# A change to a kernel

A Trainium2 kernel in Tile for eight cores. Each change is traced through the code before it is run; then its result is given, and at the end why.

## The inputs

From the reference program:

~~~python
kernel_name = 'mk_sandwich_d1_jaxref_r2_1d4a45'
~~~

The reference program's inputs, by name, type and shape, before any split over the cores:

~~~text
L0_attn_x: bfloat16 [2, 8192, 512]
L0_attn_W_zf: bfloat16 [512, 256]
L0_attn_b_zf: bfloat16 [256]
L0_attn_W_hf: bfloat16 [512, 256]
L0_attn_b_hf: bfloat16 [256]
L0_attn_W_zs: bfloat16 [512, 256]
L0_attn_b_zs: bfloat16 [256]
L0_attn_W_hs: bfloat16 [512, 256]
L0_attn_b_hs: bfloat16 [256]
L0_attn_W_g: bfloat16 [512, 512]
L0_attn_b_g: bfloat16 [512]
L0_ffn_weight: bfloat16 [512, 512]
~~~

## The kernel

This version passes the check below.

~~~python
import numpy as np
from concourse import bass, mybir
from concourse.libnrt import PhysicalAddress, get_dma_mask_from_physical, logical_to_physical_core_id
BF = mybir.dt.bfloat16
HF = mybir.dt.float16
F32 = mybir.dt.float32
ET = mybir.EngineType
ALU = mybir.AluOpType
ACTF = mybir.ActivationFunctionType
AX = mybir.AxisListType
D = 512
TB = 1024
PIECES = [(2 * p, 2 * p + 2) for p in range(8)]
def input_shard_spec():
    return {"L0_attn_x": (None, ("core_a", "core_b", "hbm"), None)}
def _hadamard():
    h = np.array([[1.0]], dtype=np.float32)
    while h.shape[0] < D:
        h = np.block([[h, h], [h, -h]])
    h[:, 0] = 0.0
    return h
A_ON_ACT = (0, 0, 1, 1)
PAIRED = (1, 1)
XN_ON_ACT = (1, 3)
NU, NV = 2, 2
STEP = 4.0
WEIGHT = {"DVE": 3.0}
PD = ("Pool", "DVE")
TT256, TT512 = (0.681, 0.335), (1.107, 0.335)
def token_rows(rows, t, split):
    if not split:
        return rows[t * 128:(t + 2) * 128, :].rearrange("(h p) d -> p h d", p=128)
    c0 = t // 4 * 512
    return rows[c0:c0 + 512, :].rearrange("(h p e) d -> e p h d", h=2, e=2)[1 - t % 4 // 2]
class Buf:
    def __init__(self, pool, shape, dt, tag, bufs):
        self.pool, self.shape, self.dt, self.tag, self.bufs = pool, shape, dt, tag, bufs
        self.users, self.tile = [], None
    @property
    def t(self):
        if self.tile is None:
            self.tile = self.pool.tile(list(self.shape), self.dt, name=self.tag, tag=self.tag, bufs=self.bufs)
        return self.tile
class Op:
    def __init__(self, n, eng, dur, fn, prio, lag):
        self.n, self.fn, self.prio, self.lag = n, fn, prio, lag
        self.where = list(zip(eng, dur)) if isinstance(eng, tuple) else [(eng, dur)]
        self.eng, self.dur = min(self.where, key=lambda w: w[1])
        self.deps, self.bufs, self.end, self.due = set(), [], None, 1e3
class Plan:
    def __init__(self):
        self.ops, self.writer, self.readers, self.bias = [], {}, {}, 0.0
    def op(self, eng, dur, fn, r=(), w=(), lag=0.0):
        o = Op(len(self.ops), eng, dur, fn, len(self.ops) + self.bias, lag)
        for k in r:
            if k in self.writer:
                o.deps.add(self.writer[k])
        for k in w:
            if k in self.writer:
                o.deps.add(self.writer[k])
            o.deps |= set(self.readers.get(k, ()))
        for k in r:
            self.readers.setdefault(k, []).append(o)
        for k in w:
            self.writer[k] = o
            self.readers[k] = []
        for b in {k[0] for k in (*r, *w) if isinstance(k, tuple) and isinstance(k[0], Buf)}:
            if not b.users or b.users[-1] is not o:
                b.users.append(o)
                o.bufs.append(b)
        o.deps.discard(o)
        self.ops.append(o)
        return o
    @staticmethod
    def hop(a, b):
        if a == b:
            return 0.13 if a in ("DVE", "Pool", "ACT") else 0.0
        return 0.2
    def rank(self):
        late = {o: o.due for o in self.ops}
        for o in reversed(self.ops):
            for d in o.deps:
                late[d] = min(late[d], late[o] - d.dur - self.hop(d.eng, o.eng) - d.lag)
        for o in self.ops:
            o.prio = late[o]
    def order(self):
        self.rank()
        free_at, held, out = {}, {}, []
        slots = {}
        todo = list(self.ops)
        left = {b: len(b.users) for o in todo for b in o.bufs}
        while todo:
            cand = []
            for o in todo:
                if any(d.end is None for d in o.deps):
                    continue
                tb = 0.0
                for b in o.bufs:
                    if b not in held:
                        fr = slots.setdefault(b.tag, [0.0] * b.bufs)
                        if not fr:
                            tb = None
                            break
                        tb = max(tb, min(fr))
                if tb is None:
                    continue
                best = None
                for eng, dur in o.where:
                    t = max([tb, free_at.get(eng, 0.0)] + [d.end + self.hop(d.eng, eng) + d.lag for d in o.deps])
                    if best is None or t + dur * WEIGHT.get(eng, 1.0) < best[0]:
                        best = (t + dur * WEIGHT.get(eng, 1.0), t, eng, dur)
                cand.append((best[1], o, best[2], best[3]))
            t0 = min(c[0] for c in cand)
            first = min((c for c in cand if c[0] <= t0 + 0.05), key=lambda c: c[1].prio)
            t, o, o.eng, o.dur = min((c for c in cand if c[2] == first[2] and c[0] <= first[0] + 0.05), key=lambda c: c[1].prio)
            for b in o.bufs:
                if b not in held:
                    fr = slots[b.tag]
                    fr.remove(min(fr))
                    held[b] = 0.0
            o.start, o.end = t, t + o.dur
            free_at[o.eng] = o.end
            for b in o.bufs:
                held[b] = max(held[b], o.end + 0.15)
                left[b] -= 1
                if not left[b]:
                    slots[b.tag].append(held[b])
            todo.remove(o)
            out.append(o)
        out.sort(key=lambda o: (o.start, o.n))
        return out
class Kernel:
    def __init__(self, tc, ins, out):
        self.tc, self.nc, self.ins, self.out = tc, tc.nc, ins, out
        self.plan = Plan()
    def op(self, *a, **k):
        return self.plan.op(*a, **k)
    def buf(self, pool, shape, dt, tag, bufs):
        return Buf(pool, shape, dt, tag, bufs)
    def small(self, tag, n=2, bufs=5):
        return Buf(self.wp, (128, n), F32, tag, bufs)
    def load(self):
        nc, ins, cp = self.nc, self.ins, self.cp
        import ml_dtypes
        x = ins["L0_attn_x"]
        self.x = [cp.tile([128, 8, D], BF, name=f"x{b}") for b in range(2)]
        self.wz = cp.tile([128, 4, D], BF, name="wz")
        self.wh = cp.tile([128, 4, D], BF, name="wh")
        self.wg = cp.tile([128, 4, D], BF, name="wg")
        self.had = cp.tile([128, 4, D], HF, name="had")
        self.wraw = cp.tile([128, 4, D], BF, name="wraw")
        self.idb = cp.tile([128, 128], BF, name="idb")
        self.idh = cp.tile([128, 128], HF, name="idh")
        self.idf = cp.tile([128, 128], F32, name="idf")
        self.bz = cp.tile([128, 4], BF, name="bz")
        self.bh = cp.tile([128, 4], BF, name="bh")
        self.bg = cp.tile([128, 4], BF, name="bg")
        self.nhalf = cp.tile([128, 8], F32, name="nhalf")
        warm = cp.tile([128, 1], F32, name="warm")
        nc.gpsimd.memset(self.nhalf[:], -0.5)
        nc.scalar.activation(out=warm[:], in_=self.nhalf[:, 0:1], func=ACTF.Sigmoid)
        eye = np.eye(128, dtype=np.float32)
        idb_d = nc.inline_tensor(eye.astype(ml_dtypes.bfloat16), "eye_bf16")
        idh_d = nc.inline_tensor(eye.astype(np.float16), "eye_fp16")
        idf_d = nc.inline_tensor(eye, "eye_fp32")
        had_d = nc.inline_tensor(_hadamard().astype(np.float16), "hadamard512")
        self.clock = 2.0
        cold = cp.tile([128, D], BF, name="cold")
        nc.vector.memset(cold[:], 0.0)
        wu = self.pm.tile([128, D], F32, name="wu", tag="v", bufs=NV)
        for k in range(16):
            nc.tensor.matmul(wu[:], lhsT=cold[:, 0:128], rhs=cold[:], start=True, stop=True)
        def ld(eng, keys, dur, dst, src):
            eng.dma_start(out=dst, in_=src)
            self.clock += dur
            self.op("LD%d" % len(self.plan.ops), self.clock, None, w=keys)
        def ldx(b, t0, t1):
            for t in range(t0, t1, 2):
                ld(nc.sync, [("x", b, t), ("x", b, t + 1)], 0.78, self.x[b][:, t:t + 2, :], token_rows(x[b], t, PAIRED[b]))
        def wload(eng, dst, name, key, dur=0.79):
            ld(eng, [key], dur, dst, ins[name][:, :].rearrange("(k p) f -> p k f", p=128))
        def bias(dst, names, key):
            for i, n in enumerate(names):
                w = 4 // len(names)
                ld(nc.scalar, [(key, i)], 0.12, dst[:, w * i:w * i + w], ins[n][:].rearrange("(f p) -> p f", p=128))
        ldx(0, 0, 2)
        ld(nc.scalar, ["idh"], 0.18, self.idh[:], idh_d[:, :])
        ldx(0, 2, 4)
        wload(nc.scalar, self.wz[:, :, 0:256], "L0_attn_W_zf", ("wz", 0))
        wload(nc.sync, self.wh[:, :, 0:256], "L0_attn_W_hf", ("wh", 0))
        bias(self.bz, ("L0_attn_b_zf", "L0_attn_b_zs"), "bz")
        bias(self.bh, ("L0_attn_b_hf", "L0_attn_b_hs"), "bh")
        wload(nc.sync, self.wz[:, :, 256:512], "L0_attn_W_zs", ("wz", 1))
        wload(nc.sync, self.wh[:, :, 256:512], "L0_attn_W_hs", ("wh", 1))
        ldx(0, 4, 8)
        ldx(1, 0, 4)
        ldx(1, 4, 8)
        ld(nc.sync, ["idf"], 0.25, self.idf[:], idf_d[:, :])
        bias(self.bg, ("L0_attn_b_g",), "bg")
        wload(nc.sync, self.wraw[:], "L0_ffn_weight", "wraw", 1.6)
        wload(nc.sync, self.wg[:], "L0_attn_W_g", "wg", 1.6)
        ld(nc.sync, ["idb"], 0.18, self.idb[:], idb_d[:, :])
        ld(nc.sync, ["had"], 1.6, self.had[:], had_d[:, :].rearrange("(k p) f -> p k f", p=128))
    def prep_nbz(self):
        self.nbz = self.cp.tile([128, 4], F32, name="nbz")
        self.op("Pool", 0.18, lambda: self.nc.gpsimd.tensor_scalar(
            out=self.nbz[:], in0=self.bz[:], scalar1=-1.0, scalar2=None, op0=ALU.mult), r=[("bz", 0), ("bz", 1)], w=["nbz"])
    def prep_wq(self):
        nc, raw, op = self.nc, self.wraw, self.op
        sc, th, nth = (self.cp.tile([128, 4], F32, name=n) for n in ("sc", "th", "nth"))
        self.wq = self.cp.tile([128, 4, D], BF, name="wq")
        for o in range(4):
            j = self.buf(self.wp, (128, D), BF, "junk", 3)
            op("ACT", 0.613, lambda j=j, o=o: nc.scalar.activation(out=j.t[:], in_=raw[:, o, :], func=ACTF.Abs, accum_out=sc[:, o:o + 1]),
               r=["wraw"], w=[(j, 0), ("sc", o)])
        op("Pool", 0.18, lambda: nc.gpsimd.tensor_scalar(out=sc[:], in0=sc[:], scalar1=1.0 / D, scalar2=1e-5, op0=ALU.mult, op1=ALU.max),
           r=[("sc", o) for o in range(4)], w=["scs"])
        op("Pool", 0.18, lambda: nc.gpsimd.tensor_scalar(out=th[:], in0=sc[:], scalar1=0.5, scalar2=None, op0=ALU.mult), r=["scs"], w=["th"])
        op("Pool", 0.18, lambda: nc.gpsimd.tensor_scalar(out=nth[:], in0=sc[:], scalar1=-0.5, scalar2=None, op0=ALU.mult), r=["scs"], w=["nth"])
        q = self.buf(self.tp, (128, 4, D), BF, "s4", 3)
        for o in range(4):
            neg = self.buf(self.wp, (128, D), BF, "wneg", 2)
            op("DVE", 0.323, lambda o=o, neg=neg: nc.vector.tensor_scalar(
                out=neg.t[:], in0=raw[:, o, :], scalar1=nth[:, o:o + 1], scalar2=sc[:, o:o + 1], op0=ALU.is_lt, op1=ALU.mult),
               r=["nth", "scs", "wraw"], w=[(neg, 0)])
            op("DVE", 0.323, lambda o=o: nc.vector.tensor_scalar(
                out=q.t[:, o, :], in0=raw[:, o, :], scalar1=th[:, o:o + 1], scalar2=sc[:, o:o + 1], op0=ALU.is_gt, op1=ALU.mult),
               r=["th", "scs", "wraw"], w=[(q, o)])
            op(PD, TT512, lambda e, o=o, neg=neg: e.tensor_tensor(
                out=q.t[:, o, :], in0=q.t[:, o, :], in1=neg.t[:], op=ALU.subtract), r=[(neg, 0)], w=[(q, o)])
        for i in range(4):
            ps = self.buf(self.pt, (128, 4, 128), BF, "pq", 1)
            def flip(i=i, ps=ps):
                for o in range(4):
                    nc.tensor.transpose(ps.t[:, o, :], q.t[:, o, i * 128:(i + 1) * 128], self.idb[:])
            op("PE", 0.27, flip, r=["idb"] + [(q, o) for o in range(4)], w=[(ps, 0)])
            m = self.small("wqm", 1, 2)
            j = self.buf(self.wp, (128, D), BF, "junk", 3)
            op("ACT", 0.571, lambda j=j, ps=ps, m=m: nc.scalar.activation(
                out=j.t[:], in_=ps.t[:].rearrange("p a b -> p (a b)"), func=ACTF.Copy, accum_out=m.t[:]), r=[(ps, 0)], w=[(j, 0), (m, 0)])
            op("Pool", 0.18, lambda m=m: nc.gpsimd.tensor_scalar(out=m.t[:], in0=m.t[:], scalar1=-1.0 / D, scalar2=None, op0=ALU.mult),
               w=[(m, 0)])
            op("ACT", 0.571, lambda i=i, ps=ps, m=m: nc.scalar.activation(
                out=self.wq[:, i, :], in_=ps.t[:].rearrange("p a b -> p (a b)"), func=ACTF.Identity, bias=m.t[:], scale=1.0),
               r=[(ps, 0), (m, 0)], w=[("wq", i)])
    def p1_group(self, b, cg):
        nc, op = self.nc, self.op
        xt, t0 = self.x[b], cg * 4
        st = self.buf(self.wp, (128, 4, 6), F32, "st1", 2)
        mv = self.buf(self.wp, (128, 4, 2), F32, "mv1", 2)
        rs, nm = self.small("rs1", 4, 2), self.small("nm1", 4, 2)
        for t in range(4):
            op("DVE", 0.602, lambda t=t: nc.vector.bn_stats(out=st.t[:, t, :], in_=xt[:, t0 + t, :]), r=[("x", b, t0 + t)], w=[(st, t)])
            op("DVE", 0.075, lambda t=t: nc.vector.bn_aggr(out=mv.t[:, t, :], in_=st.t[:, t, :]), r=[(st, t)], w=[(mv, t)])
        xT = self.buf(self.tp, (128, 4, 512), HF, "xT", 2)
        for h in range(2):
            hs = slice(2 * h, 2 * h + 2)
            op("Pool", 0.18, lambda hs=hs: nc.gpsimd.tensor_scalar(out=rs.t[:, hs], in0=mv.t[:, hs, 1], scalar1=1e-5, scalar2=None, op0=ALU.add),
               r=[(mv, 2 * h), (mv, 2 * h + 1)], w=[(rs, h)])
            op("Pool", 0.664, lambda hs=hs: nc.gpsimd.tensor_tensor(out=rs.t[:, hs], in0=rs.t[:, hs], in1=self.nhalf[:, 0:2], op=ALU.pow),
               w=[(rs, h)])
            if {2 * h, 2 * h + 1} & set(XN_ON_ACT):
                op("DVE", 0.07, lambda hs=hs: nc.vector.scalar_tensor_tensor(
                    out=nm.t[:, hs], in0=mv.t[:, hs, 0], scalar=-1.0, in1=rs.t[:, hs], op0=ALU.mult, op1=ALU.mult),
                   r=[(mv, 2 * h), (mv, 2 * h + 1), (rs, h)], w=[(nm, h)])
            ps = self.buf(self.pt, (128, 4, 2, 128), HF, ("po", "py")[h], 1)
            for i in range(2):
                t = 2 * h + i
                xn = self.buf(self.wp, (128, D), HF, "xn", 3)
                if t in XN_ON_ACT:
                    op("ACT", 0.707, lambda t=t, xn=xn: nc.scalar.activation(
                        out=xn.t[:], in_=xt[:, t0 + t, :], func=ACTF.Identity, scale=rs.t[:, t:t + 1], bias=nm.t[:, t:t + 1]),
                       r=[("x", b, t0 + t), (nm, h), (rs, h)], w=[(xn, 0)])
                else:
                    op("DVE", 0.323, lambda t=t, xn=xn: nc.vector.tensor_scalar(
                        out=xn.t[:], in0=xt[:, t0 + t, :], scalar1=mv.t[:, t, 0:1], scalar2=rs.t[:, t:t + 1], op0=ALU.subtract, op1=ALU.mult),
                       r=[("x", b, t0 + t), (mv, t), (rs, h)], w=[(xn, 0)])
                def flip(xn=xn, ps=ps, i=i):
                    for k in range(4):
                        nc.tensor.transpose(ps.t[:, k, i, :], xn.t[:, k * 128:(k + 1) * 128], self.idh[:])
                op("PE", 0.27, flip, r=["idh", (xn, 0)], w=[(ps, i)])
            op("ACT", 0.904, lambda ps=ps, h=h: nc.scalar.activation(
                out=xT.t[:, :, h * 256:(h + 1) * 256], in_=ps.t[:].rearrange("p a b c -> p a (b c)"), func=ACTF.Copy),
               r=[(ps, 0), (ps, 1)], w=[(xT, h)])
        cols = slice(cg * 512, (cg + 1) * 512)
        c0 = cg * 512
        pr = self.buf(self.tp, (128, 4, 128 if PAIRED[b] else 256), F32, f"pr{b}", 1)
        grp = self.grp[b]
        for f in range(4):
            fs = slice(f * 128, (f + 1) * 128)
            a, bb = self.a[b][f], self.bb[b][f]
            ka, kb = ("a", b, f, cg), ("b", b, f, cg)
            def mm(ps, w, fs=fs):
                for k in range(4):
                    nc.tensor.matmul(ps.t[:], lhsT=w[:, k, fs], rhs=xT.t[:, k, :], start=(k == 0), stop=(k == 3))
            pz = self.buf(self.pm, (128, 512), F32, "u", NU)
            ph = self.buf(self.pm, (128, 512), F32, "v", NV)
            z = self.buf(self.wp, (128, 512), F32, "z", 2)
            op("PE", 1.06, lambda mm=mm, pz=pz: mm(pz, self.wz), r=[("wz", f // 2), (xT, 0), (xT, 1)], w=[(pz, 0)])
            op("ACT", 0.571, lambda pz=pz, z=z, f=f: nc.scalar.activation(
                out=z.t[:], in_=pz.t[:], func=ACTF.Sigmoid, bias=self.bz[:, f:f + 1], scale=1.0),
               r=[("bz", f // 2), (pz, 0)], w=[(z, 0)])
            op("PE", 1.06, lambda mm=mm, ph=ph: mm(ph, self.wh), r=[("wh", f // 2), (xT, 0), (xT, 1)], w=[(ph, 0)])
            if A_ON_ACT[2 * b + cg]:
                op("ACT", 0.571, lambda pz=pz, a=a, f=f: nc.scalar.activation(
                    out=a[:, cols], in_=pz.t[:], func=ACTF.Sigmoid, bias=self.nbz[:, f:f + 1], scale=-1.0),
                   r=["nbz", (pz, 0)], w=[ka])
            else:
                op("Pool", 0.577, lambda z=z, a=a: nc.gpsimd.tensor_scalar(
                    out=a[:, cols], in0=z.t[:], scalar1=-1.0, scalar2=1.0, op0=ALU.mult, op1=ALU.add), r=[(z, 0)], w=[ka])
            op("DVE", 0.663, lambda ph=ph, z=z, bb=bb, f=f: nc.vector.scalar_tensor_tensor(
                out=bb[:, cols], in0=ph.t[:], scalar=self.bh[:, f:f + 1], in1=z.t[:], op0=ALU.add, op1=ALU.mult),
               r=[("bh", f // 2), (ph, 0), (z, 0)], w=[kb])
            ao, ae, bo, be = a[:, c0:c0 + 256], a[:, c0 + 256:c0 + 512], bb[:, c0:c0 + 256], bb[:, c0 + 256:c0 + 512]
            if PAIRED[b]:
                pb = self.buf(self.tp, (128, 256), F32, "pb", 2)
                op(PD, TT256, lambda e, pb=pb, ao=ao, be=be: e.tensor_tensor(out=pb.t[:], in0=be, in1=ao, op=ALU.mult),
                   r=[ka, kb], w=[(pb, 0)])
                op(PD, TT256, lambda e, ao=ao, ae=ae: e.tensor_tensor(out=ao, in0=ao, in1=ae, op=ALU.mult), w=[ka])
                op(PD, TT256, lambda e, pb=pb, bo=bo: e.tensor_tensor(out=bo, in0=pb.t[:], in1=bo, op=ALU.add),
                   r=[(pb, 0)], w=[kb])
                op(PD, (0.42, 0.2), lambda e, f=f, a=a: e.tensor_tensor(
                    out=pr.t[:, f, :], in0=a[:, c0:c0 + 128], in1=a[:, c0 + 128:c0 + 256], op=ALU.mult), r=[ka], w=[(pr, f)])
                jk = self.buf(self.tp, (128, 256), F32, "jk", 2)
                op("DVE", 0.58, lambda jk=jk, ao=ao, bo=bo: nc.vector.tensor_tensor_scan(
                    out=jk.t[:], data0=ao, data1=bo, initial=0.0, op0=ALU.mult, op1=ALU.add), r=[ka, kb], w=[(jk, 0)])
            else:
                op("Pool", 0.681, lambda f=f, ao=ao, ae=ae: nc.gpsimd.tensor_tensor(out=pr.t[:, f, :], in0=ao, in1=ae, op=ALU.mult),
                   r=[ka], w=[(pr, f)])
                jk = self.buf(self.tp, (128, 512), F32, "jl", 2)
                op("DVE", 1.116, lambda jk=jk, a=a, bb=bb: nc.vector.tensor_tensor_scan(
                    out=jk.t[:], data0=a[:, cols], data1=bb[:, cols], initial=0.0, op0=ALU.mult, op1=ALU.add), r=[ka, kb], w=[(jk, 0)])
            op("DVE", 0.069, lambda jk=jk, f=f: nc.vector.tensor_copy(out=grp[:, cg, 1, f:f + 1], in_=jk.t[:, jk.shape[1] - 1:jk.shape[1]]),
               r=[(jk, 0)], w=[("ge", b, cg, f)])
        al = [(pr, f) for f in range(4)]
        for w, d in ((128, 1.25), (64, 0.72), (32, 0.42))[PAIRED[b]:]:
            op("Pool", d, lambda w=w: nc.gpsimd.tensor_tensor(
                out=pr.t[:, :, 0:w], in0=pr.t[:, :, 0:w], in1=pr.t[:, :, w:2 * w], op=ALU.mult), w=al)
        op("DVE", 0.202, lambda: nc.vector.tensor_reduce(out=grp[:, cg, 0, :], in_=pr.t[:, :, 0:32], axis=AX.X, op=ALU.mult),
           r=al, w=[("ga", b, cg)])
    def p1_ends(self, b):
        nc, op, cc = self.nc, self.op, self.cc
        pay = self.cp.tile([128, 2, 4], F32, name=f"pay{b}")
        g = self.grp[b]
        ge = [("ge", b, c, f) for c in range(2) for f in range(4)]
        op("DVE", 0.077, lambda: nc.vector.tensor_tensor(out=pay[:], in0=g[:, 0], in1=g[:, 1, 0:1, :].broadcast_to([128, 2, 4]), op=ALU.mult),
           r=ge + [("ga", b, 0), ("ga", b, 1)], w=[("pay", b)])
        op("DVE", 0.073, lambda: nc.vector.tensor_tensor(out=pay[:, 1, :], in0=pay[:, 1, :], in1=g[:, 1, 1, :], op=ALU.add),
           r=ge, w=[("pay", b)])
        pp = self.buf(self.pt, (128, 512), F32, "py", 1)
        payT = self.cp.tile([8, 128], F32, name=f"payT{b}")
        op("PE", 0.4, lambda: nc.tensor.transpose(pp.t[0:8, 0:128], pay[:].rearrange("p a f -> p (a f)"), self.idf[:]),
           r=["idf", ("pay", b)], w=[(pp, 0)])
        op("DVE", 0.2, lambda: nc.vector.tensor_copy(out=payT[:], in_=pp.t[0:8, 0:128]), r=[(pp, 0)], w=[("payT", b)])
        def send():
            inc = cc.remote_dma_broadcast_einops(self.every[b][:], payT[:], remote_sem=cc.sems[b], repeat="R p f -> S (R p) f")
            cc.wait_inc(cc.sems[b], inc, acquire=[self.every[b][:]])
        op("Pool", 0.1, send, r=[("payT", b)], w=[("every", b)], lag=4.0)
    def carry(self, b):
        nc, op, ev, grp = self.nc, self.op, self.every[b], self.grp[b]
        S = self.cp.tile([128, 4, 9], F32, name=f"S{b}")
        car = self.cp.tile([128, 2, 4], F32, name=f"car{b}")
        self.car[b] = car
        nc.vector.memset(S[:, :, 0:1], 0.0)
        pe = self.buf(self.pt, (128, 512), F32, "py", 1)
        er = self.cp.tile([128, 8, 8], F32, name=f"er{b}")
        op("PE", 0.2, lambda: nc.tensor.transpose(pe.t[:, 0:64], ev[:], self.idf[0:64, 0:64]), r=["idf", ("every", b)], w=[(pe, 0)])
        def ranks():
            nc.vector.tensor_copy(out=er[:], in_=pe.t[:, 0:64].rearrange("p (r j) -> p r j", r=8))
            for f in range(4):
                nc.vector.tensor_tensor_scan(out=S[:, f, 1:9], data0=er[:, :, f], data1=er[:, :, 4 + f], initial=0.0,
                                             op0=ALU.mult, op1=ALU.add)
        op("DVE", 0.4, ranks, r=[(pe, 0)], w=[("S", b)])
        op("DVE", 0.07, lambda: nc.vector.tensor_copy(out=car[:, 0, :].unsqueeze(2), in_=S[:, :, bass.ds(self.pid, 1)]),
           r=[("S", b)], w=[("car", b, 0)])
        ge = [("ge", b, 0, f) for f in range(4)]
        op("DVE", 0.07, lambda: nc.vector.tensor_tensor(out=car[:, 1, :], in0=car[:, 0, :], in1=grp[:, 0, 0, :], op=ALU.mult),
           r=[("car", b, 0), ("ga", b, 0)], w=[("car", b, 1)])
        op("DVE", 0.07, lambda: nc.vector.tensor_tensor(out=car[:, 1, :], in0=car[:, 1, :], in1=grp[:, 0, 1, :], op=ALU.add),
           r=ge, w=[("car", b, 1)])
    def gate(self, g):
        nc, op = self.nc, self.op
        b, cg = divmod(g, 2)
        cols = slice(cg * 512, (cg + 1) * 512)
        hT = self.buf(self.tp, (128, 4, 514), BF, "hT", 3)
        c0 = cg * 512
        if PAIRED[b]:
            op("DVE", 0.07, lambda: nc.vector.tensor_copy(out=hT.t[:, :, 1:2], in_=self.car[b][:, cg, :].unsqueeze(2)),
               r=[("car", b, cg)], w=[(hT, "c")])
        for f in range(4):
            a, bb = self.a[b][f], self.bb[b][f]
            ks = [("a", b, f, cg), ("b", b, f, cg)]
            if not PAIRED[b]:
                op("DVE", 1.176, lambda f=f, a=a, bb=bb: nc.vector.tensor_tensor_scan(
                    out=hT.t[:, f, 2:514], data0=a[:, cols], data1=bb[:, cols],
                    initial=self.car[b][:, cg, f:f + 1], op0=ALU.mult, op1=ALU.add), r=ks + [("car", b, cg)], w=[(hT, f, 0), (hT, f, 1)])
                continue
            op("DVE", 0.62, lambda f=f, a=a, bb=bb: nc.vector.tensor_tensor_scan(
                out=hT.t[:, f, 2:258], data0=a[:, c0:c0 + 256], data1=bb[:, c0:c0 + 256],
                initial=self.car[b][:, cg, f:f + 1], op0=ALU.mult, op1=ALU.add), r=ks + [("car", b, cg)], w=[(hT, f, 0)])
            tm = self.buf(self.tp, (128, 256), F32, "pb", 2)
            op(PD, TT256, lambda e, f=f, a=a, tm=tm: e.tensor_tensor(
                out=tm.t[:], in0=hT.t[:, f, 1:257], in1=a[:, c0 + 256:c0 + 512], op=ALU.mult),
               r=ks + [(hT, f, 0), (hT, "c")], w=[(tm, 0)])
            op(PD, TT256, lambda e, f=f, bb=bb, tm=tm: e.tensor_tensor(
                out=hT.t[:, f, 258:514], in0=tm.t[:], in1=bb[:, c0 + 256:c0 + 512], op=ALU.add),
               r=ks + [(tm, 0)], w=[(hT, f, 1)])
        oT = self.buf(self.tp, (128, 4, 512), BF, "s4", 3)
        for j in range(4):
            pg = self.buf(self.pm, (128, 512), F32, "g", 5 - NU - NV)
            gt = self.buf(self.wp, (128, 512), HF, "gt", 2)
            def mm(pg=pg, j=j):
                for k in range(4):
                    nc.tensor.matmul(pg.t[:], lhsT=self.wg[:, k, j * 128:(j + 1) * 128], rhs=hT.t[:, k, 2:514], start=(k == 0), stop=(k == 3))
            op("PE", 1.06, mm, r=["wg"] + [(hT, f, e) for f in range(4) for e in range(2)], w=[(pg, 0)])
            op("ACT", 0.571, lambda pg=pg, gt=gt, j=j: nc.scalar.activation(
                out=gt.t[:], in_=pg.t[:], func=ACTF.Sigmoid, bias=self.bg[:, j:j + 1], scale=1.0), r=[("bg", 0), (pg, 0)], w=[(gt, 0)])
            op(PD, TT512, lambda e, gt=gt, j=j: e.tensor_tensor(out=oT.t[:, j, :], in0=gt.t[:], in1=hT.t[:, j, 2:514], op=ALU.mult),
               r=[(gt, 0), (hT, j, 0), (hT, j, 1)], w=[(oT, j)])
        self.oT[g] = oT
    def flips(self, src, ps, ident):
        nc = self.nc
        for i in range(2):
            def flip(i=i):
                for k in range(4):
                    nc.tensor.transpose(ps.t[:, k, i, :], src.t[:, i, k * 128:(k + 1) * 128], ident[:])
            self.op("PE", 0.27, flip, r=[(src, i)], w=[(ps, i)])
    def tail(self, p):
        nc, op, small = self.nc, self.op, self.small
        b, t0 = divmod(2 * p, 8)
        x, oT = self.x[b], self.oT[p // 2]
        T2 = range(2)
        po = self.buf(self.pt, (128, 2, D), BF, "po", 1)
        st = self.buf(self.wp, (128, 2, 6), F32, "st2", 3)
        mv = self.buf(self.wp, (128, 2, 2), F32, "mv2", 3)
        ro, c = small("ro"), small("c")
        y = self.buf(self.wp, (128, 2, D), HF, "y", 5)
        for i in T2:
            def back(i=i):
                c0 = (2 * (p % 2) + i) * 128
                for j in range(4):
                    nc.tensor.transpose(po.t[:, i, j * 128:(j + 1) * 128], oT.t[:, j, c0:c0 + 128], self.idb[:])
            op("PE", 0.27, back, r=["idb"] + [(oT, j) for j in range(4)], w=[(po, i)])
            op("DVE", 0.6, lambda i=i: nc.vector.bn_stats(out=st.t[:, i, :], in_=po.t[:, i, :]), r=[(po, i)], w=[(st, i)])
            op("DVE", 0.075, lambda i=i: nc.vector.bn_aggr(out=mv.t[:, i, :], in_=st.t[:, i, :]), r=[(st, i)], w=[(mv, i)])
        op("DVE", 0.07, lambda: nc.vector.tensor_scalar(out=ro.t[:], in0=mv.t[:, :, 1], scalar1=1e-5, scalar2=None, op0=ALU.add),
           r=[(mv, 0), (mv, 1)], w=[(ro, 0)])
        op("Pool", 0.664, lambda: nc.gpsimd.tensor_tensor(out=ro.t[:], in0=ro.t[:], in1=self.nhalf[:, 0:2], op=ALU.pow), w=[(ro, 0)])
        op("DVE", 0.07, lambda: nc.vector.scalar_tensor_tensor(out=c.t[:], in0=mv.t[:, :, 0], scalar=-1.0, in1=ro.t[:], op0=ALU.mult, op1=ALU.mult),
           r=[(mv, 0), (mv, 1), (ro, 0)], w=[(c, 0)])
        for i in T2:
            op("ACT", 0.664, lambda i=i: nc.scalar.activation(
                out=y.t[:, i, :], in_=po.t[:, i, :], func=ACTF.Identity, scale=ro.t[:, i:i + 1], bias=c.t[:, i:i + 1]),
               r=[(po, i), (ro, 0), (c, 0)], w=[(y, i)])
            op(PD, TT512, lambda e, i=i: e.tensor_tensor(out=y.t[:, i, :], in0=y.t[:, i, :], in1=x[:, t0 + i, :], op=ALU.add),
               r=[("x", b, t0 + i)], w=[(y, i)])
        py = self.buf(self.pt, (128, 4, 2, 128), HF, "py", 1)
        yT = self.buf(self.wp, (128, 4, 2, 128), HF, "yT", 2)
        self.flips(y, py, self.idh)
        op("ACT", 0.904, lambda: nc.scalar.activation(out=yT.t[:], in_=py.t[:], func=ACTF.Copy), r=[(py, 0), (py, 1)], w=[(yT, 0)])
        am, kk, vy, es = (small(n) for n in ("am", "kk", "vy", "es"))
        q = self.buf(self.wp, (128, 2, D), BF, "q", 2)
        for i in T2:
            ph = self.buf(self.pm, (128, D), F32, "u", NU)
            def mm(ph=ph, i=i):
                for k in range(4):
                    nc.tensor.matmul(ph.t[:], lhsT=yT.t[:, k, i, :], rhs=self.had[:, k, :], start=(k == 0), stop=(k == 3))
            op("PE", 1.06, mm, r=["had", (yT, 0)], w=[(ph, 0)])
            op("DVE", 0.6, lambda ph=ph, i=i: nc.vector.tensor_reduce(
                out=am.t[:, i:i + 1], in_=ph.t[:], axis=AX.X, op=ALU.max, apply_absolute_value=True), r=[(ph, 0)], w=[(am, i)])
            op("DVE", 0.07, lambda i=i: nc.vector.tensor_scalar(
                out=am.t[:, i:i + 1], in0=am.t[:, i:i + 1], scalar1=float(1e-5 * np.sqrt(512e-5)), scalar2=1.0 / 7.0,
                op0=ALU.max, op1=ALU.mult), w=[(am, i)])
            op("DVE", 0.075, lambda i=i: nc.vector.reciprocal(out=kk.t[:, i:i + 1], in_=am.t[:, i:i + 1]), r=[(am, i)], w=[(kk, i)])
            op("ACT", 0.571, lambda ph=ph, i=i: nc.scalar.activation(
                out=q.t[:, i, :], in_=ph.t[:], func=ACTF.Copy, scale=kk.t[:, i:i + 1], bias=192.0), r=[(ph, 0), (kk, i)], w=[(q, i)])
            j = self.buf(self.wp, (128, D), BF, "junk", 3)
            op("ACT", 0.571, lambda ph=ph, i=i, j=j: nc.scalar.activation(
                out=j.t[:], in_=ph.t[:], func=ACTF.Square, scale=1.0 / D, accum_out=vy.t[:, i:i + 1]), r=[(ph, 0)], w=[(j, 0), (vy, i)])
        both = [(kk, 0), (kk, 1), (vy, 0), (vy, 1)]
        op("DVE", 0.07, lambda: nc.vector.scalar_tensor_tensor(out=es.t[:], in0=vy.t[:], scalar=1e-5, in1=kk.t[:], op0=ALU.add, op1=ALU.mult),
           r=both, w=[(es, 0)])
        op("DVE", 0.07, lambda: nc.vector.scalar_tensor_tensor(out=es.t[:], in0=es.t[:], scalar=5.12e-3, in1=kk.t[:], op0=ALU.mult, op1=ALU.mult),
           r=both, w=[(es, 0)])
        pq = self.buf(self.pt, (128, 4, 2, 128), BF, "pq", 1)
        qT = self.buf(self.wp, (128, 4, 2, 128), BF, "qT", 2)
        vv, rv = small("vv"), small("rv")
        self.flips(q, pq, self.idb)
        op("ACT", 0.904, lambda: nc.scalar.activation(out=qT.t[:], in_=pq.t[:], func=ACTF.Copy, bias=-192.0), r=[(pq, 0), (pq, 1)], w=[(qT, 0)])
        pvs = [self.buf(self.pm, (128, D), F32, "v", NV) for i in T2]
        for i in T2:
            def mm(i=i):
                for k in range(4):
                    nc.tensor.matmul(pvs[i].t[:], lhsT=qT.t[:, k, i, :], rhs=self.wq[:, k, :], start=(k == 0), stop=(k == 3))
            op("PE", 1.06, mm, r=[(qT, 0)] + [("wq", k) for k in range(4)], w=[(pvs[i], 0)])
            j = self.buf(self.wp, (128, D), BF, "junk", 3)
            op("ACT", 0.571, lambda i=i, j=j: nc.scalar.activation(
                out=j.t[:], in_=pvs[i].t[:], func=ACTF.Square, scale=1.0 / np.sqrt(D), accum_out=vv.t[:, i:i + 1]),
               r=[(pvs[i], 0)], w=[(j, 0), (vv, i)])
        op("DVE", 0.07, lambda: nc.vector.tensor_tensor(out=rv.t[:], in0=vv.t[:], in1=es.t[:], op=ALU.add),
           r=[(vv, 0), (vv, 1), (es, 0)], w=[(rv, 0)])
        op("Pool", 0.664, lambda: nc.gpsimd.tensor_tensor(out=rv.t[:], in0=rv.t[:], in1=self.nhalf[:, 0:2], op=ALU.pow), w=[(rv, 0)])
        for i in T2:
            op("DVE", 0.663, lambda i=i: nc.vector.scalar_tensor_tensor(
                out=x[:, t0 + i, :], in0=pvs[i].t[:], scalar=rv.t[:, i:i + 1], in1=y.t[:, i, :], op0=ALU.mult, op1=ALU.add),
               r=[(pvs[i], 0), (rv, 0), (y, i)], w=[("x", b, t0 + i)])
    def ship(self, i):
        nc, tc, out, cc = self.nc, self.tc, self.out, self.cc
        a, e = PIECES[i]
        b, t0 = divmod(a, 8)
        land = self.land[i]
        mine = self.x[b][:, t0:t0 + e - a, :]
        def rows(s):
            return token_rows(out[b, s * TB:(s + 1) * TB, :], t0, PAIRED[b])
        def send():
            for arm in tc.SwitchCoreId([ET.Pool, ET.SP], n=512):
                r = arm.logical % 8
                p0 = logical_to_physical_core_id(arm.logical - r, arm.node_id_4)
                if r:
                    pa = PhysicalAddress.from_phys(p0, node_id=arm.node_id_4)
                    mask = get_dma_mask_from_physical(arm.pa.phys, p0)
                    dst = land[r - 1] if self.in_dram[i] else land[:, r - 1]
                    cc.remote_dma(dst, mine, remote_sem=cc.sems[2 + i], pid=pa.pnc, routing_id=pa.rid, dma_engine_mask=mask)
                else:
                    cc.wait_entry_barrier(synchronizes=[])
                    total = 0
                    for s in range(1, 8):
                        ps = logical_to_physical_core_id(arm.logical + s, arm.node_id_4)
                        total += get_dma_mask_from_physical(ps, p0).bit_count()
                    cc.wait_inc(cc.sems[2 + i], total, acquire=[land[:]])
                    nc.sync.dma_start(out=rows(0), in_=mine)
                    for s in range(1, 8):
                        nc.sync.dma_start(out=rows(s), in_=land[s - 1] if self.in_dram[i] else land[:, s - 1])
        self.op("Pool", 0.7, send, r=[("x", b, t) for t in range(t0, t0 + e - a)]).due = i * STEP
    def build(self):
        self.oT = {}
        self.prep_nbz()
        self.p1_group(0, 0)
        self.p1_group(0, 1)
        self.p1_ends(0)
        self.p1_group(1, 0)
        self.p1_group(1, 1)
        self.p1_ends(1)
        self.prep_wq()
        for b in range(2):
            self.carry(b)
            for g in (2 * b, 2 * b + 1):
                self.gate(g)
                for p in (2 * g, 2 * g + 1):
                    self.tail(p)
                    self.ship(p)
    def run(self):
        tc, nc = self.tc, self.nc
        with tc.sbuf_pool(name="const", bufs=1) as self.cp, \
                tc.sbuf_pool(name="big", bufs=1) as self.tp, \
                tc.sbuf_pool(name="work", bufs=2) as self.wp, \
                tc.psum_pool(name="pt", bufs=1) as self.pt, \
                tc.psum_pool(name="pm", bufs=5) as self.pm:
            self.pid = nc.vector.partition_id()
            cp = self.cp
            self.every = [cp.tile([64, 128], F32, name=f"every{b}") for b in range(2)]
            self.in_dram = [i < len(PIECES) - 1 for i in range(len(PIECES))]
            self.land = [nc.dram_tensor(f"land{i}", [7, 128, e - a, D], BF) if self.in_dram[i]
                         else cp.tile([128, 7, e - a, D], BF, name=f"land{i}") for i, (a, e) in enumerate(PIECES)]
            self.a = [[cp.tile([128, TB], F32, name=f"a{b}{f}") for f in range(4)] for b in range(2)]
            self.bb = [[cp.tile([128, TB], F32, name=f"b{b}{f}") for f in range(4)] for b in range(2)]
            self.grp = [cp.tile([128, 2, 2, 4], F32, name=f"grp{b}") for b in range(2)]
            self.car = [None, None]
            self.load()
            with tc.collective(replica_groups=[list(range(8))],
                               shared_outs=[l[:] for l in self.land] + [e[:] for e in self.every],
                               sems=2 + len(PIECES)) as self.cc:
                self.build()
                with tc.manual_schedule(engines={ET.PE, ET.Activation, ET.DVE, ET.Pool}):
                    for o in self.plan.order():
                        if o.fn is not None and len(o.where) > 1:
                            o.fn({"DVE": nc.vector, "Pool": nc.gpsimd}[o.eng])
                        elif o.fn is not None:
                            o.fn()
def kernel(tc, ins, outs):
    Kernel(tc, ins, outs[0]).run()
~~~

## The check

Each version is built for the chip and then run in the instruction-level simulator with its race detector on. The run must end, and the outputs must be finite and agree with the reference within bounds. A version can fail by a data race, a semaphore race, a deadlock, NaN or inf, wrong values, a read of memory that it has not written, or a refusal by the build. The simulator fills memory that was never written with NaN and refuses most reads of bytes that still belong to an earlier tile. Tile gives a tile its slot at its first write; tiles of one tag take their slots in the order in which the code first writes them, while other ready work may be reordered; a deadlock over slots is found when the kernel is built.

## Change 1, to the kernel above

~~~diff
--- before.py
+++ after.py
@@ -19,9 +19,10 @@
         h = np.block([[h, h], [h, -h]])
     h[:, 0] = 0.0
     return h
-A_ON_ACT = (0, 0, 1, 1)
-PAIRED = (1, 1)
+A_ON_ACT = (1, 1, 0, 0)
+PAIRED = (1, 0)
 XN_ON_ACT = (1, 3)
+LAND_DRAM, LAND_AB = (0, 1, 2), (4, 5)
 NU, NV = 2, 2
 STEP = 4.0
 WEIGHT = {"DVE": 3.0}
@@ -338,13 +339,13 @@
                 out=pr.t[:, :, 0:w], in0=pr.t[:, :, 0:w], in1=pr.t[:, :, w:2 * w], op=ALU.mult), w=al)
         op("DVE", 0.202, lambda: nc.vector.tensor_reduce(out=grp[:, cg, 0, :], in_=pr.t[:, :, 0:32], axis=AX.X, op=ALU.mult),
            r=al, w=[("ga", b, cg)])
-    def p1_ends(self, b):
+    def p1_ends(self, b, after=()):
         nc, op, cc = self.nc, self.op, self.cc
         pay = self.cp.tile([128, 2, 4], F32, name=f"pay{b}")
         g = self.grp[b]
         ge = [("ge", b, c, f) for c in range(2) for f in range(4)]
         op("DVE", 0.077, lambda: nc.vector.tensor_tensor(out=pay[:], in0=g[:, 0], in1=g[:, 1, 0:1, :].broadcast_to([128, 2, 4]), op=ALU.mult),
-           r=ge + [("ga", b, 0), ("ga", b, 1)], w=[("pay", b)])
+           r=ge + [("ga", b, 0), ("ga", b, 1), *after], w=[("pay", b)])
         op("DVE", 0.073, lambda: nc.vector.tensor_tensor(out=pay[:, 1, :], in0=pay[:, 1, :], in1=g[:, 1, 1, :], op=ALU.add),
            r=ge, w=[("pay", b)])
         pp = self.buf(self.pt, (128, 512), F32, "py", 1)
@@ -355,7 +356,7 @@
         def send():
             inc = cc.remote_dma_broadcast_einops(self.every[b][:], payT[:], remote_sem=cc.sems[b], repeat="R p f -> S (R p) f")
             cc.wait_inc(cc.sems[b], inc, acquire=[self.every[b][:]])
-        op("Pool", 0.1, send, r=[("payT", b)], w=[("every", b)], lag=4.0)
+        op("Pool", 0.1, send, r=[("payT", b), *after], w=[("every", b)], lag=4.0)
     def carry(self, b):
         nc, op, ev, grp = self.nc, self.op, self.every[b], self.grp[b]
         S = self.cp.tile([128, 4, 9], F32, name=f"S{b}")
@@ -418,6 +419,7 @@
             op(PD, TT512, lambda e, gt=gt, j=j: e.tensor_tensor(out=oT.t[:, j, :], in0=gt.t[:], in1=hT.t[:, j, 2:514], op=ALU.mult),
                r=[(gt, 0), (hT, j, 0), (hT, j, 1)], w=[(oT, j)])
         self.oT[g] = oT
+        return [(hT, f, e) for f in range(4) for e in range(2)]
     def flips(self, src, ps, ident):
         nc = self.nc
         for i in range(2):
@@ -527,7 +529,7 @@
                     for s in range(1, 8):
                         ps = logical_to_physical_core_id(arm.logical + s, arm.node_id_4)
                         total += get_dma_mask_from_physical(ps, p0).bit_count()
-                    cc.wait_inc(cc.sems[2 + i], total, acquire=[land[:]])
+                    cc.wait_inc(cc.sems[2 + i], total, acquire=[land])
                     nc.sync.dma_start(out=rows(0), in_=mine)
                     for s in range(1, 8):
                         nc.sync.dma_start(out=rows(s), in_=land[s - 1] if self.in_dram[i] else land[:, s - 1])
@@ -540,15 +542,17 @@
         self.p1_ends(0)
         self.p1_group(1, 0)
         self.p1_group(1, 1)
-        self.p1_ends(1)
         self.prep_wq()
-        for b in range(2):
-            self.carry(b)
-            for g in (2 * b, 2 * b + 1):
+        self.carry(0)
+        done = self.gate(0) + self.gate(1)
+        self.p1_ends(1, done)
+        self.carry(1)
+        for g in range(4):
+            if g > 1:
                 self.gate(g)
-                for p in (2 * g, 2 * g + 1):
-                    self.tail(p)
-                    self.ship(p)
+            for p in (2 * g, 2 * g + 1):
+                self.tail(p)
+                self.ship(p)
     def run(self):
         tc, nc = self.tc, self.nc
         with tc.sbuf_pool(name="const", bufs=1) as self.cp, \
@@ -559,16 +563,30 @@
             self.pid = nc.vector.partition_id()
             cp = self.cp
             self.every = [cp.tile([64, 128], F32, name=f"every{b}") for b in range(2)]
-            self.in_dram = [i < len(PIECES) - 1 for i in range(len(PIECES))]
-            self.land = [nc.dram_tensor(f"land{i}", [7, 128, e - a, D], BF) if self.in_dram[i]
-                         else cp.tile([128, 7, e - a, D], BF, name=f"land{i}") for i, (a, e) in enumerate(PIECES)]
-            self.a = [[cp.tile([128, TB], F32, name=f"a{b}{f}") for f in range(4)] for b in range(2)]
-            self.bb = [[cp.tile([128, TB], F32, name=f"b{b}{f}") for f in range(4)] for b in range(2)]
+            self.ab0 = [cp.tile([128, 4, TB], F32, name=n) for n in ("a0", "b0")]
+            ab1 = [cp.tile([128, 4, TB], F32, name=n) for n in ("a1", "b1")]
+            self.a = [[u[:, f, :] for f in range(4)] for u in (self.ab0[0], ab1[0])]
+            self.bb = [[u[:, f, :] for f in range(4)] for u in (self.ab0[1], ab1[1])]
+            self.in_dram = [i in LAND_DRAM for i in range(len(PIECES))]
+            self.land, self.shared = [], []
+            for i, (a, e) in enumerate(PIECES):
+                if i in LAND_DRAM:
+                    self.land.append(nc.dram_tensor(f"land{i}", [7, 128, e - a, D], BF)[:])
+                    self.shared.append(self.land[i])
+                elif i in LAND_AB:
+                    u = self.ab0[LAND_AB.index(i)]
+                    self.land.append(u[:].rearrange("p f t -> p (f t)").bitcast(BF)[:, 0:7 * (e - a) * D].rearrange(
+                        "p (s t d) -> p s t d", s=7, t=e - a))
+                    self.shared.append(u[:])
+                else:
+                    u = cp.tile([128, 7, e - a, D], BF, name=f"land{i}")
+                    self.land.append(u[:])
+                    self.shared.append(u[:])
             self.grp = [cp.tile([128, 2, 2, 4], F32, name=f"grp{b}") for b in range(2)]
             self.car = [None, None]
             self.load()
             with tc.collective(replica_groups=[list(range(8))],
-                               shared_outs=[l[:] for l in self.land] + [e[:] for e in self.every],
+                               shared_outs=self.shared + [e[:] for e in self.every],
                                sems=2 + len(PIECES)) as self.cc:
                 self.build()
                 with tc.manual_schedule(engines={ET.PE, ET.Activation, ET.DVE, ET.Pool}):
~~~

### Trace

1. The diff, hunk by hunk.
 - Constants: `A_ON_ACT` becomes (1, 1, 0, 0) and `PAIRED` (1, 0). `LAND_DRAM = (0, 1, 2)` and `LAND_AB = (4, 5)` are new.
 - `p1_ends` takes `after`, extra plan keys on the first `pay` op and on the send.
 - `gate` returns its eight `hT` keys.
 - `ship`: `acquire=[land]`, since `land` is now an access pattern.
 - `build`: gates 0 and 1 run before `p1_ends(1, done)`. Then come `carry(1)` and all the tails.
 - `run`: `a0`, `b0`, `a1`, `b1` become four tiles [128, 4, 1024] F32. Landing areas 0 to 2 are DRAM, 4 and 5 are views of `a0` and `b0`, and 3, 6 and 7 are tiles of `cp`.
 - `shared_outs` uses `self.shared`.

2. Batch 1 unpaired. `token_rows(..., False)` takes rows t*128 to (t+2)*128 as "(h p) d -> p h d". `ldx(1, ...)` and `rows(s)` both read `PAIRED[1]`, so load and store agree. In `p1_group`, `pr1` is [128, 4, 256] and the slice `[PAIRED[b]:]` starts at 0, giving widths 128, 64, 32. The products cover 256, 128 and 64 columns, and the final reduce takes 32. The last `jl` column is 511 by `jk.shape[1] - 1`, the end of the 512-token chunk. In `gate`, the unpaired scan writes columns 2 to 514, and the "c" column is neither written nor read. These shapes close.

3. `A_ON_ACT`: for b = 0 the ACT path reads `nbz`, produced by `prep_nbz`, the first op in `build`. For b = 1 Pool computes 1 - z in SBUF with both operands in SBUF, so GpSimd does not touch PSUM. Closed.

4. Landing views. `u[:].rearrange("p f t -> p (f t)").bitcast(BF)` has 8192 bf16 per partition. The slice takes 7*2*512 = 7168, reshaped to (7, 2, 512). For i = 4 the index is 0 (`a0`), for i = 5 it is 1 (`b0`). `land[:, r - 1]` with r = 1 to 7 is in range. Partition is dim 0 and later dims stay in the row. Closed.

5. Can a remote write to `a0` on core 0 arrive while core 0 still reads it? A sender ships piece 4 only after `tail(4)`, which needs `gate(2)`, `carry(1)` and `every[1]`. `every[1]` is complete only once core 0's own broadcast has arrived. Core 0's send for b = 1 follows `payT1`, whose `pay` op lists `*after`, the `hT` keys of gates 0 and 1. Those keys are written by the ops that read `a0` and `b0`: the scan, the multiply into `tm`, and the add of `bb`. The add may run on Pool or DVE. The send itself is a Pool op with the same keys, and the DVE side reaches it through `payT`. The plan therefore places every such read before the send. Completion of a Pool read before the broadcast starts rests on waits that are not traced here. No counterexample is visible.

6. Does the new order close a cycle? `p1_ends(1)` waits for gates 0 and 1, which need `carry(0)` and `every[0]`, sent by `p1_ends(0)`, which has no `after`. `hT` has three slots: gates 0 and 1 hold two, and gate 2 can take the third. `s4` has three: the `q` of `prep_wq`, then `oT0` and `oT1`; `oT2` waits for one to be freed, and `q` frees without a tail. `py` has one slot, used by each op chain and returned. No cycle appears.

7. Space is the remaining place, since two landing tiles more are in SBUF. Each is 7*2*512*2 = 14336 bytes per partition. Before, `i < len(PIECES) - 1` left only piece 7 in SBUF; now 3, 6 and 7 are there, 43008 bytes. The total is added up in bytes per partition, with 32-byte padding.

8. Pool `const`:
 - `every` 1024; the four a/b tiles 4*16384 = 65536; landings 43008; `grp` 128: 109696.
 - `x` 2*8192 = 16384; `wz`, `wh`, `wg`, `had`, `wraw` 5*4096 = 20480: 146560.
 - identities 256 + 256 + 512 = 1024; biases 96; `nhalf` and `warm` 64; `cold` 1024: 148768.
 - `nbz`, `sc`, `th`, `nth` 128; `wq` 4096: 152992.
 - `pay` 64; `payT` 1024; `S` 320; `car` 64; `er` 512: 154976.

9. Pool `big`: `xT` 2*4096 = 8192; `pr0` 2048; `pr1` now 4096; `pb` 2*1024; `jk` 2*1024; `jl` 2*2048 = 4096, new because batch 1 is unpaired; `s4` 3*4096 = 12288; `hT` 3*4128 = 12384. Sum 47200.

10. Pool `work`: `junk` 3072; `wneg` 2048; `wqm` 64; `st1`, `mv1`, `rs1`, `nm1` 384; `xn` 3072; `z` 4096; `gt` 2048; `st2` and `mv2` 288; eight small tags of five slots 1280; `y` 5*2048 = 10240; `yT`, `q`, `qT` 3*4096 = 12288. Sum 38880.

11. Total 154976 + 47200 + 38880 = 241056 bytes. The Trainium skill's page "SBUF — State Buffer" gives 224 KiB active per partition, 229376 bytes, and about 208 KiB, 212992 bytes, after the DMA-descriptor scratch. The total exceeds the usable size by about 28,200 bytes and even the whole partition by 11680.

12. Is the sum inflated? For the version before, subtract 2*14336 for two landings, 4096 for `jl` and 2048 for the growth of `pr1`: 206240, which fits under about 208 KiB with about 6,600 spare. That agrees with a version that builds. The growth is 34816 against that margin. The aliasing of landings 4 and 5 saves nothing relative to the start, as those two were in DRAM before.

13. Could tiles share space? The three pools are opened in one `with` and live together. Slots are shared here only within a tag. The landings carry distinct names `land3`, `land6`, `land7`, as `x0` and `x1` do, which are both live in the `bufs=1` pool. If the three did share a single slot through the variable `u`, the sum would be 212384, but all three are listed in `shared_outs` together and would then contend for one slot. That reading does not rescue the change either.

14. Weighing. The shapes, the batch layout and the handshake that frees `a0` and `b0` hold on the printed lines. Allocation precedes any execution and does not depend on the schedule: 241056 bytes are requested where at most 229376 exist. The forecast is that the build refuses the kernel for lack of SBUF space; the slot deadlock of step 13 is a distant second.

Verdict before the run: the build refuses it (chance of passing: 7 in 100).

### Result

The version was refused by the build.

~~~text
ValueError: Not enough space for pool "work" with 37.96875 kb per partition, max_allocated=0 in MemoryType.SB. There was 10.40625 kb per partition left
Pool allocated at kernel.py:639
~~~

## Trying a fix

Steps 7 to 11 found this: "work" asks 37.96875 KB, step 10's 38880 bytes, with 10.40625 KB, 10656 bytes, left. The repair must free 28224 bytes. Landings 3 and 6, new in SBUF, hold 28672; piece 7 was there before.

~~~diff
--- before.py
+++ after.py
@@ -23,5 +23,5 @@
 PAIRED = (1, 0)
 XN_ON_ACT = (1, 3)
-LAND_DRAM, LAND_AB = (0, 1, 2), (4, 5)
+LAND_DRAM, LAND_AB = (0, 1, 2, 3, 6), (4, 5)
 NU, NV = 2, 2
 STEP = 4.0
~~~

Landings 3 and 6 go to DRAM, as before the change, while 4 and 5 keep reusing `a0` and `b0`. The pool "work" then finds 39328 bytes for 38880, a margin of 448. `in_dram` follows the same tuple, so both the sends and the loads index the right axis. The risk that the first fault hid is the reuse: Pool reads of `a0` and `b0` may not be seen as finished before the second broadcast. Chance of passing: 62 in 100.

The patched version passed the check.

The pass confirms that the pools fit with landings 3 and 6 in DRAM; it was not run on a chip. The patch cures the refusal and adds no order. It gives up the two landings that had new SBUF tiles of their own, but keeps 4 and 5 in `a0` and `b0`, the unpaired batch 1 and the later second broadcast. The check found no race in the reuse that the forecast feared. The check shows no second fault.

## Why change 1 failed

The rule is that the pools `const`, `big` and `work`, open in one `with`, must fit in one SBUF partition together. It comes from the message, and the SBUF page's figure of about 208 KiB usable agrees with it.

In the passing kernel `i < len(PIECES) - 1` kept every landing but `land7` in DRAM, and `PAIRED = (1, 1)` never asked for the tag `jl`. The tag `jl` and the larger `pr1` add 6144 bytes, which the patched version keeps and still fits; `land3` and `land6` add the 28672 that do not fit.

On a chip. The build refuses this version, so no program exists and nothing reaches a chip.

The trace in hindsight. Steps 7 to 11 decided it. The total of step 10 is the message's request for "work" to the byte. `const` and `big` in steps 8 and 9 sum to 202176 bytes, which leaves 10816 of 212992, against the reported 10656; the printed code does not explain the other 160.

Step 5 is false in part: "Those keys are written by the ops that read `a0` and `b0`: the scan, the multiply into `tm`, and the add of `bb`". The multiply writes `(tm, 0)`, which is not in the returned keys; it is covered only because the add depends on it.

The refusal settles step 13's doubt: the landings do not share one slot. The reuse of `a0` and `b0` in step 5 and the slot order in step 6 were first tested by the patched version, which keeps both and passed. How the last Pool reads are ordered before the broadcast is not traced here.

To carry over. When a change moves buffers from DRAM into SBUF, enlarges a tile or enables a path with its own tags, add up all the pools that are open together, per partition, against the usable size, and count a view of an existing tile as no new bytes.
